# A change to a kernel

A Trainium2 kernel in raw Bass. Each change is traced through the code before it is run; then its result is given, and at the end why.

## The inputs

The reference program's inputs, by name, type and shape:

~~~text
L0_attn_x: float32 [4, 2048, 256]
L0_attn_qkv_w: float32 [256, 768]
L0_attn_qkv_b: float32 [768]
L0_attn_out_w: float32 [256, 256]
L0_attn_out_b: float32 [256]
L0_ffn_gate_w: float32 [16, 256]
L0_ffn_gate_bias: float32 [16]
L0_ffn_w1: float32 [16, 192, 256]
L0_ffn_w2: float32 [16, 256, 192]
L0_ffn_w3: float32 [16, 192, 256]
L0_ffn_ws1: float32 [192, 256]
L0_ffn_ws2: float32 [256, 192]
L0_ffn_ws3: float32 [192, 256]
L0_c: float32 [4, 256]
L0_wmod: float32 [256, 1536]
~~~

## The kernel

This version passes the check below. Parts that the changes do not touch are left out, as marked.

~~~python
from contextlib import ExitStack
import numpy as np
import concourse.bass as bass
from concourse import mybir
F32 = mybir.dt.float32
I32 = mybir.dt.int32
U32 = mybir.dt.uint32
BF16 = mybir.dt.bfloat16
ALU = mybir.AluOpType
ACT = mybir.ActivationFunctionType
AX = mybir.AxisListType
B, T, D, H, HD = 4, 2048, 256, 16, 16
N = B * T
NT = N // 128
E, I, G = 16, 192, 4
IH = I - 128
NE = E + 1
TOPK = 4
PARTS = 2
FIRST = (0, 32)
TILES = (32, 32)
MT = max(TILES)
NI = tuple(n * TOPK + E - 1 for n in TILES)
BIG = 1e30
EPS = 1e-5
XT, PT_, NP, XI, YG, RB, XQ, YO, OS = 3, 2, 9, 5, 3, 8, 6, 3, 3
OWN = 5
STEPS = [(c, kt) for c in range(4) for kt in range(4 * c + 4)]
W_PARTS = ((0, 3), (3, 6), (6, 9), (9, 12), (12, 15), (15, NE))
ROUTE_SLOTS = 167
LOADS = [(z, 64 * odd + row, odd, k, n) for odd in (0, 1)
         for z, row, k, n in ((0, 0, 0, 2), (0, 32, 0, 2), (1, 0, 0, 1), (1, 16, 0, 1), (1, 32, 1, 1), (1, 48, 1, 1))]
LOADS += [(z, 64 - 64 * odd + row, odd, k, 1) for odd in (0, 1) for z, row, k in ((0, 0, 2), (0, 16, 0), (1, 0, 0), (1, 16, 2))]
NL = len(LOADS)
class Arena:
    def __init__(self, nc, at, end=None):
        self.nc, self.at, self.end = nc, at, end
    def __call__(self, name, shape, dt):
        size = (int(np.prod(shape[1:])) * (2 if dt == BF16 else 4) + 31) // 32 * 32
        assert self.end is None or self.at + size <= self.end, name
        t = self.nc.alloc_sbuf_tensor_at(name, shape, dt, offset=self.at)
        self.at += size
        return t
class Sems(dict):
    def __init__(self, nc, ctx):
        self.nc, self.ctx = nc, ctx
    def __missing__(self, name):
        self[name] = self.ctx.enter_context(self.nc.semaphore(name))
        return self[name]
class Once:
    def __init__(self, eng):
        self.eng, self.seen = eng, {}
    def wait_ge(self, sem, value):
        if self.seen.get(sem.num, 0) < value:
            self.eng.wait_ge(sem, value)
            self.seen[sem.num] = value
class Order:
    def __init__(self):
        self.items, self.nth = [], {}
    def __call__(self, name, *at):
        seen = self.nth.setdefault(name, {})
        seen[at] = len(seen) + 1
        self.items.append((name, *at))
    def n(self, name, *at):
        return self.nth[name][at]
    def has(self, name, *at):
        return at in self.nth.get(name, {})
class Units:
    def __init__(self):
        self.count, self.names, self.bank, self.before = 0, [], {}, {}
        self.banks = [1, 7]
    def __call__(self, *item):
        n = len(self.banks)
        self.bank[item] = self.banks[self.count % n]
        self.before[item] = self.names[self.count - n] if self.count >= n else None
        self.names.append(item)
        self.count += 1
def max_items(g):
    for p in (0, 1):
        for t in range(16):
            for kc in range(t // 4 + 1):
                for j in (2 * p, 2 * p + 1):
                    yield ("max", g, j, t, kc)
def plan():
# ... lines 85 to 87 left out
    def unit(name, *at):
        if name in ("max", "nturn", "o_proj", "o_turn", "o_logits", "cnt"):
            u(name, *at)
        o(name, *at)
    for c in range(XT):
        o("x", c)
    o("norm", 0)
    o("mod")
    o("rows", 0)
    o("x", XT)
    o("turn", 0, 0)
    o("norm", 1)
# ... lines 100 to 103 left out
    def maximum(item):
        unit(*item)
        g, j, t, kc = item[1:]
        if (j % 2, t, kc) == (1, 15, 3):
            o("neg", g, j // 2)
            turns.append([3, ("nturn", g, j // 2)])
        else:
            for x in list(turns):
                x[0] -= 1
                if x[0] == 0:
                    turns.remove(x)
                    unit(*x[1])
# ... lines 116 to 132 left out
    def fill(c):
        nonlocal filled
        if c >= 8:
            filled += 1
            while len(early) > total - total * filled // 96:
                maximum(early.pop(0))
# ... lines 139 to 174 left out
    def tick():
        for x in list(late):
            x[0] -= 1
            if x[0] <= 0:
                late.remove(x)
                for item in x[1]:
                    o(*item)
    def project(b):
        stages = ("o_load", "o_proj", "o_x1", "o_stat", "o_h2", "o_turn", "o_logits")
        for it in range(16 + len(stages) - 1):
            for d in reversed(range(len(stages))):
                if 0 <= it - d < 16:
                    while stages[d] == "o_proj" and not o.has("pack", b, 3, (it - d) // 4):
                        yield
                    unit(stages[d], b, it - d)
                    yield
    def route(p):
        o("route0", p)
        while not o.has("o_logits", (FIRST[p] + TILES[p] - 1) // 16, 15):
            yield
        o("sge", p)
        for k in range(ROUTE_SLOTS):
            if k in (81, 82):
                unit("cnt", p, k - 81)
            o("route", p, k)
            yield
# ... lines 201 to 214 left out
    def chain(*gens):
        for f in gens:
            yield from f
    def drain(f):
        for _ in f:
            pass
    def pumped(pumps):
        for x in pumps:
            x[1] += x[2]
            while x[1] >= 1:
                x[1] -= 1
                next(x[0], None)
    pend = []
    def values(g, i):
        c, kt = STEPS[i]
        o("pv", g, i)
        if kt == 4 * c + 3:
            o("oc", g // 4, g % 4, c)
            late.append([6, [("inv", g // 4, g % 4, c)]])
            late.append([10, [("on", g // 4, g % 4, c)]])
            late.append([11, [("pack", g // 4, g % 4, c)]])
# ... lines 236 to 239 left out
    def maxima(upto):
        nonlocal done
        while done < upto:
            maximum(mu[done])
            done += 1
    def flat_turns():
        while turns:
            unit(*turns.pop(0)[1])
# ... lines 248 to 265 left out
        at = done
# ... lines 267 to 328 left out
    def shared_down():
        for b in range(B):
            for f in (0, 1):
                o("w2g", b, f)
                yield
# ... lines 334 to 336 left out
    def once(name, *at):
        while not o.has(name, *at):
            yield
# ... lines 340 to 347 left out
    for m in range(len(jobs) + 3):
# ... lines 349 to 365 left out
        if m < len(jobs):
            o("jin", m)
            if m + XQ - 1 < len(jobs):
                o("jload", m + XQ - 1)
        if 1 <= m <= len(jobs):
            o("jgate", m - 1)
# ... lines 372 to 376 left out
def program(nc, x, wqk, wv, bqk, bv, wo, ob, gw, gbias, w13, w2, cT, wmod, ropec, ropes, consts, fconst, out):
    def scratch(name, shape, dt=F32):
        return nc.dram_tensor(name, shape, dt, kind="Internal").ap()
# ... lines 380 to 388 left out
    with ExitStack() as ctx:
        s = Sems(nc, ctx)
        PB = ctx.enter_context(nc.psum_tensor("PB", [128, 8, 512], F32))
        A = Arena(nc, (int(nc.sbuf_base) + 31) // 32 * 32)
# ... lines 393 to 403 left out
        L = A("L", [128, NT, 16], F32)
# ... lines 405 to 410 left out
        FC = MT + NI[0] + 1 + 1 + 2 * E
        fc_s = A("fc_s", [128, FC], F32)
        osb = A("osb", [128, OS, 512], F32)
        d16 = A("d16", [128, 2, 16], F32)
        r16 = A("r16", [128, 2, 16], F32)
        rden = A("rden", [128, 2, 512], F32)
        xin = A("xin", [128, XI, 256], F32)
        xo = A("xo", [128, 2, 256], F32)
        h2t = A("h2t", [128, 3, 256], F32)
        lT = A("lT", [128, 2, 128], F32)
        gaB = A("gaB", [128, 256], F32)
        modB = A("modB", [128, 2, 256], F32)
        st6f = A("st6f", [128, 2, 6], F32)
        mvf = A("mvf", [128, 2, 2], F32)
        vef = A("vef", [128, 2], F32)
        rsf = A("rsf", [128, 2], F32)
        Rsg, Rsb, Rrk, Rcm, Rsa = (A(f"R{n}", [128, MT, 16], F32) for n in ("sg", "sb", "rk", "cm", "sa"))
        Rselb = A("Rselb", [128, MT, 16], BF16)
        Rwsum = A("Rwsum", [128, MT], F32)
        cnt, ntile, zidx, zpad = (A(f"R{n}", [128, 16], F32) for n in ("cnt", "ntile", "zidx", "zpad"))
        cend = A("cend", [128, 2, 16], F32)
        zidu = A("zidu", [128, PARTS, 16], U32)
        utri = A("utri", [128, 128], BF16)
        onesb = A("onesb", [128, 128], BF16)
        qo_at = A.at
        QO = A("QO", [128, 3, 4, T], BF16)
        ko_at = A.at
        KO = A("KO", [128, 3, 4, T], BF16)
        v_at = A.at
        V = A("V", [128, 2, 16, 68], F32)
        P = A("P", [128, NP, 2, 512], F32)
        ON = A("ON", [128, 2, T], F32)
        assert A.at <= int(nc.sbuf_usable_end)
        set2 = 2 * 4 * T * 2
        pools = [Arena(nc, nh_end, qo_at), Arena(nc, v_at + 16 * 68 * 4, int(nc.sbuf_usable_end))]
        one = 4 * T * 2
        late_pools = [Arena(nc, qo_at + one, qo_at + set2), Arena(nc, ko_at + one, ko_at + set2)]
        def A_(name, shape, dt, pools=pools):
            size = (int(np.prod(shape[1:])) * (2 if dt == BF16 else 4) + 31) // 32 * 32
            pool = next(p for p in [*pools, *late_pools] if p.at + size <= p.end)
            return pool(name, shape, dt)
        pt = [A_(f"pt{w}", [128, 3, 4, 512], BF16, late_pools) for w in range(PT_)]
        ta = A_("ta", [128, 2, 512], F32, late_pools)
        tb = A_("tb", [128, 2, 512], F32, late_pools)
        r = A_("r", [128, 2, 4, 512], F32)
        pe_at = next(p.at for p in pools if p.at + 16384 <= p.end)
        pe_ = A_("pe_", [128, 2, 4, 512], F32)
        wm_s = nc.alloc_sbuf_tensor_at("wm_s", [128, 2, 1536], F32, offset=pe_at)
        graw = nc.alloc_sbuf_tensor_at("graw", [4, 4, 256], F32, offset=pe_at + 12288)
        vst = A_("vst", [128, 2, 4, 4, 68], F32)
        xt = A_("xt", [128, XT, 4, 256], F32)
        xn = A_("xn", [128, 2, 4, 256], F32)
        hT = A_("hT", [128, 2, 2, 512], F32)
        rC = A_("rC", [128, T], F32)
        rS = A_("rS", [128, T], F32)
        cT_s = A_("cT_s", [128, 2, 4], F32)
        ce = A_("ce", [128, 2, 4], F32)
        cd = A_("cd", [128, 2, 4], F32)
        cr = A_("cr", [128, 2, 4], F32)
        sc = A_("sc", [128, 2, 4], F32)
        cons = A_("cons", [128, 2, 128], F32)
        gneg = A_("gneg", [4, 2, 256], F32)
        gsg = A_("gsg", [4, 2, 256], F32)
        wqk_s = A_("wqk_s", [128, 2, 512], F32)
        wv_s = A_("wv_s", [128, 2, 256], F32)
        bqk_s = A_("bqk_s", [128, 4], F32)
        bv_s = A_("bv_s", [128, 2], F32)
        bvB = A_("bvB", [128, 2, 128], F32)
        st6 = A_("st6", [128, 2, 4, 6], F32)
        mv = A_("mv", [128, 2, 4, 2], F32)
        ve = A_("ve", [128, 2, 4], F32)
        rstd = A_("rstd", [128, 2, 4], F32)
        assert ko_at - qo_at == 32 * 2 * I * 4 and NE <= 32
        W13 = nc.alloc_sbuf_tensor_at("W13", [128, 2, 32, 2 * I], F32, offset=qo_at)
        w_end = NE * 2 * I * 4
        xq3 = nc.alloc_sbuf_tensor_at("xq", [128, 3, 256], F32, offset=ko_at + w_end)
        xT = nc.alloc_sbuf_tensor_at("xT", [128, 2, 2, 128], F32, offset=ko_at + w_end + 3 * 256 * 4)
        assert w_end + 5 * 256 * 4 <= set2
        A.at = qo_at + w_end
        W2 = [A("W20", [128, NE, 256], F32)]
        GB = A("GB", [128, 4, 256], F32)
        assert A.at <= ko_at
        A.at = ko_at + w_end + 5 * 256 * 4
        W2.append(A("W21", [128, NE, 256], F32))
        assert A.at <= v_at
        A.at = v_at
        sl = A("sl", [128, 2, 256], F32)
        haT = A("haT", [128, 2, 2, 128], F32)
        yo2 = A("yo", [128, 2, 256], F32)
        ws = A("ws", [128, 2, 2, 2 * I], F32)
        yg = A("yg", [128, YG, 4, 256], F32)
        xq6 = A("xq6", [128, XQ - 3, 256], F32)
        W2S = [x[:, :, :].rearrange("p a (b c) -> p (a b) c", c=256) for x in (osb, rden)]
        yo = [yo2[:, 0], yo2[:, 1], mx[:, :, :, :].rearrange("p j t k -> p (j t k)")]
        xq = [*(xq3[:, k] for k in range(3)), *(xq6[:, k] for k in range(XQ - 3))]
        acc = A("acc", [128, MT, 256], F32)
        assert A.at <= int(nc.sbuf_usable_end)
        flat = {n: t[:, :, :].rearrange("p t e -> p (t e)") for n, t in (("sg", Rsg), ("rk", Rrk), ("sa", Rsa))}
        hs = [flat["sg"][:, 0:256], flat["sg"][:, 256:512], flat["rk"][:, 0:256]]
        zr = flat["sa"][:, 0:256]
        xch = x.rearrange("(c t p) d -> c p t d", t=4, p=128)
        def nb(step):
            c, kt = STEPS[step]
            q0 = max(c * 512, kt * 128)
            return (c + 1) * 512 - q0, q0 - c * 512
        def diag(step):
            return STEPS[step][1] >= 4 * STEPS[step][0]
        def chunk(g, i):
            return 4 * g + STEPS[i][0]
        def pbuf(g, i, p):
            return (2 * (40 * g + i) + p) % NP
        def pbuf_before(g, i, p):
            k = 2 * (40 * g + i) + p - NP
            return None if k < 0 else (k // 2 // 40, k // 2 % 40)
        def cut(g, i, p):
            return o.n("cut", g, i, p)
        n_cut = 0
        o.nth["cut"] = {}
        n_w = [0] * PT_
        w_done = {}
        n_lo = {"v": 0, "g": 0}
        lo_done = {}
        n_rows = {"w_x1": [0] * XI, "w_h2": [0] * 3, "l_xi": [0] * XI}
        rows_done = {}
        n_hs = {}
        n_y = {}
        y_last = {}
        n_out = [0] * YO
        out_done = {}
        n_xs = [0] * XI
        xs_done = {}
        hs_n = 0
        hs_slot, hs_done, s_done, s_last = {}, {}, {}, {}
        yg_n = 0
        yg_slot, yg_done = {}, {}
        n_yg = [0] * YG
        for name, *at in o.items:
            if name == "exp" and diag(at[1]):
                n_cut += 1
                o.nth["cut"][tuple(at)] = n_cut
            if name == "lo":
                c = at[0]
                n_w[c % PT_] += 12 * 16
                w_done[c] = n_w[c % PT_]
                on = "v" if c < OWN or c > 13 else "g"
                n_lo[on] += 1
                lo_done[c] = (s[f"lo_{on}"], n_lo[on])
# ... lines 558 to 596 left out
        def last_with(count, key):
            return count[key]
        freed = {}
        for item, before in u.before.items():
# ... lines 601 to 620 left out
        after = {item for item in o.items[start:] if item in u.bank}
# ... lines 622 to 624 left out
        def max_n(g, j):
            return o.n("max", g, j, 15, 3)
        pv_last = {g: o.n("pv", g, 39) for g in range(16)}
        n_logits = o.nth["o_logits"]
        def t_x1(i):
            return s[f"w_x1{i % XI}"], rows_done["w_x1", i]
        def t_h2(i):
            return s[f"w_h2{i % 3}"], rows_done["w_h2", i]
# ... lines 633 to 635 left out
        def _(sync):
# ... lines 637 to 639 left out
            def load_x(c):
                sync.dma_start(xt[:, c % XT], xch[c]).then_inc(s[f"l_x{c % XT}"], 16)
            def load_xi(b, t):
                i = 16 * b + t
                sync.dma_start(xin[:, i % XI], x[128 * i:128 * i + 128, :]).then_inc(s[f"l_xi{i % XI}"], 16)
            for name, *at in o.items:
                if name == "x":
                    (c,) = at
                    if c >= XT:
                        q.wait_ge(s["xn"], c - XT + 1)
                    load_x(c)
                    if c == 0:
# ... lines 652 to 662 left out
                elif name == "gates":
                    q.wait_ge(s["gate"], 8)
                    sync.dma_start(mod_d.rearrange("n b d -> b n d"), graw[:, :, :]).then_inc(s["w_mod"], 16)
                elif name == "vstore":
                    (c,) = at
                    q.wait_ge(s["vb"], 2 * c + 2)
                    sync.dma_start(v_d[c // 4].rearrange("g p t e -> p g t e")[:, :, 4 * (c % 4):4 * (c % 4) + 4, :],
                                   vst[:, c % 2]).then_inc(s[f"w_v{c % 2}"], 16)
                elif name == "lo":
                    (c,) = at
                    w, b, tok = c % PT_, c // 4, (c % 4) * 512
                    q.wait_ge(*lo_done[c])
                    for z in (0, 1):
                        for k in range(3):
                            for half in (0, 1):
                                sync.dma_start(parts_d[b, :, z, k, 8 * half:8 * half + 8, tok:tok + 512],
                                               pt[w][:, k, 2 * z + half, :]).then_inc(s[f"w_p{w}"], 16)
                elif name == "loadg":
                    g, part = at
                    b, h0, k3 = g // 4, 4 * (g % 4), (g + 2) % 3
                    if g == 0:
                        for c in (1, 2, 3):
                            q.wait_ge(s[f"w_p{c % PT_}"], w_done[c])
                    elif g > 2:
                        q.wait_ge(s["pv"], pv_last[g - 3])
# ... lines 688 to 699 left out
                elif name == "attend":
                    for w in range(PT_):
                        q.wait_ge(s[f"w_p{w}"], n_w[w])
                    for k in (0, 1):
                        q.wait_ge(s[f"w_v{k}"], 8 * 16)
                    q.wait_ge(s["w_mod"], 16)
                    for p in (0, 1):
# ... lines 707 to 719 left out
                elif name == "oc":
# ... lines 721 to 723 left out
                    if n >= 2:
                        q.wait_ge(s["rd"], n - 1)
                    sync.dma_start(d16[:, k, :], osb[16:113:32, n % OS, :].rearrange("p (a f) -> p a f", f=16)).then_inc(s[f"l_d{k}"], 16)
                elif name == "inv":
                    b, gi, c = at
# ... lines 729 to 737 left out
                elif name == "pack":
# ... lines 739 to 743 left out
                    for j in range(4):
                        row = 64 * (gi % 2) + 16 * j
                        sync.dma_start(ON[row:row + 16, gi // 2, 512 * c:512 * c + 512],
                                       osb[32 * j:32 * j + 16, n % OS, :]).then_inc(s[f"w_on{n % OS}"], 16)
                elif name == "o_load":
                    b, t = at
# ... lines 750 to 756 left out
                    if i >= XI:
                        q.wait_ge(s["xn2"], i - XI + 1)
                        q.wait_ge(*t_x1(i - XI))
                    load_xi(b, t)
                elif name == "o_x1":
                    b, t = at
                    i = 16 * b + t
                    q.wait_ge(s["x1"], i + 1)
                    sync.dma_start(x1_d[128 * i:128 * i + 128, :], xin[:, i % XI]).then_inc(s[f"w_x1{i % XI}"], 16)
                elif name == "o_h2":
                    b, t = at
# ... lines 768 to 788 left out
                elif name == "jload":
                    (n,) = at
                    kind, p, i = jobs[n]
                    q.wait_ge(s["pv"], pv_last[14 if n < 3 else 15])
                    if n >= XQ:
                        q.wait_ge(s["jt"], n - XQ + 1)
                    if kind == "s":
                        q.wait_ge(*t_h2(i))
                        sync.dma_start(xq[n % XQ], h2_d[128 * i:128 * i + 128, :]).then_inc(s[f"l_q{n % XQ}"], 16)
                    else:
                        for k in range(3):
                            q.wait_ge(s[f"w_s{p}{k}"], s_last[p, k])
                        sync.dma_start(xq[n % XQ], xg_d[p][128 * i:128 * i + 128, :]).then_inc(s[f"l_q{n % XQ}"], 16)
                elif name == "xload":
                    (i,) = at
                    if i >= XI:
                        q.wait_ge(s["res"], i - XI + 1)
                    else:
                        q.wait_ge(s["xn2"], NT)
                        for k in range(XI):
                            q.wait_ge(*t_x1(NT - 1 - k))
                    q.wait_ge(*t_x1(i))
                    sync.dma_start(xin[:, i % XI], x1_d[128 * i:128 * i + 128, :]).then_inc(s[f"l_x1{i % XI}"], 16)
                elif name == "jdown":
                    (n,) = at
                    kind, p, i = jobs[n]
                    if kind == "x":
                        q.wait_ge(s["yo"], o.n("jdown", n))
                        sync.dma_start(y_d[p][128 * i:128 * i + 128, :], yo[n % YO]).then_inc(y_last[n][0], 16)
                elif name == "fin":
                    (i,) = at
                    n = sum(NI) + i
                    q.wait_ge(s["yo"], n + 1)
                    sync.dma_start(out[128 * i:128 * i + 128, :], yo[n % YO]).then_inc(y_last[n][0], 16)
                elif name == "second":
                    q.wait_ge(s["pv"], pv_last[15])
# ... lines 825 to 828 left out
        def _(pe):
# ... lines 830 to 832 left out
            def expert(n):
                kind, p, i = jobs[n]
                if kind != "x":
                    return slice(E, E + 1)
                if (p, i) not in regs:
                    k = min(RB, NI[p] + 1 - i)
                    half = i // RB % 2 * RB
                    pe.load(pe_regs[half:half + k], tile_e[p][:, i:i + k])
                    for j in range(k):
                        regs[p, i + j] = pe.snap(pe_regs[half + j], min_val=0, max_val=E)
                return bass.ds(regs[p, i], 1)
            for name, *at in o.items:
# ... lines 845 to 884 left out
                elif name == "v":
                    c, i = at
                    if i % 2 == 0:
                        if 2 * c + i // 2:
                            q.wait_ge(s["vb"], 2 * c + i // 2)
                        else:
                            q.wait_ge(s["gate"], 8)
                    for f in (0, 1):
                        mm = pe.matmul(PB[:, 6, 256 * (i % 2):256 * (i % 2) + 256], hT[:, c % 2, f, 128 * i:128 * i + 128],
# ... lines 894 to 1013 left out
                elif name == "jin":
                    (n,) = at
                    k = n % 2
                    q.wait_ge(s[f"l_q{n % XQ}"], 16 * (n // XQ + 1))
                    if n >= 2:
                        q.wait_ge(s["xT"], n - 1)
# ... lines 1020 to 1040 left out
                elif name == "jdown":
# ... lines 1042 to 1047 left out
                    else:
                        for wait in done_before:
                            q.wait_ge(*wait)
                    q.wait_ge(s["p0"], 3 if kind == "x" else 3 + 2 * B)
                    for f in (0, 1):
                        w = W2[f][:, expert(n), :] if kind == "x" else W2S[f][:, i // 16, :]
# ... lines 1054 to 1056 left out
        def _(dve):
# ... lines 1058 to 1071 left out
            for lo, v, cols in ((0, 0, 0), (0, 1, 64), (64, 0, 0), (64, 1, 64)):
                half = slice(lo, lo + 64)
                dve.tensor_copy(pick[half, v, cols:cols + 64], cons[half, 0, lo:lo + 64]).then_inc(s["c_k"], 1)
                dve.tensor_copy(tri[half, v, cols:cols + 64], cons[half, 1, lo:lo + 64]).then_inc(s["c_k"], 1)
            dve.tensor_copy(tri[0:64, 0, 64:128], cons[0:64, 1, 64:128]).then_inc(s["c_k"], 1)
            step = [0]
# ... lines 1078 to 1087 left out
                def prev():
                    if step[0]:
                        q.wait_ge(s["rt"], step[0])
                def done(ins):
                    step[0] += 1
                    ins.then_inc(s["rt"], 1)
                def tt(out, a, b, op):
                    prev()
                    done(dve.tensor_tensor(out, a, b, op))
                def ts(out, a, s1, s2, op0, op1=None):
                    prev()
                    if op1 is None:
                        done(dve.tensor_scalar(out, a, s1, s2, op0))
                    else:
                        done(dve.tensor_scalar(out, a, s1, s2, op0, op1))
                def stt(out, a, scalar, b, op0, op1):
                    prev()
                    done(dve.scalar_tensor_tensor(out=out, in0=a, scalar=scalar, in1=b, op0=op0, op1=op1))
                def cp(out, a):
                    prev()
                    done(dve.tensor_copy(out, a))
                def fill(out, value):
                    prev()
                    done(dve.memset(out, value))
                def add_up(out, a):
                    prev()
                    done(dve.tensor_reduce(out, a, AX.X, ALU.add))
                def ranks(vals, rank, tmp, n):
                    for d in range(1, n):
                        tt(tmp[:, :, 0:n - d], vals[:, :, 0:n - d], vals[:, :, d:n], ALU.is_ge)
                        yield
                        tt(rank[:, :, d:n], rank[:, :, d:n], tmp[:, :, 0:n - d], ALU.add)
                        yield
                        stt(rank[:, :, 0:n - d], rank[:, :, 0:n - d], 1.0, tmp[:, :, 0:n - d], ALU.add, ALU.subtract)
                        yield
# ... lines 1123 to 1245 left out
            for name, *at in o.items:
                item = (name, *at)
                if name == "norm":
                    (c,) = at
                    z = c % 2
                    q.wait_ge(s[f"l_x{c % XT}"], 16 * (c // XT + 1))
                    for i in range(4):
                        dve.bn_stats(st6[:, z, i, :], xt[:, c % XT, i, :]).then_inc(s["ln"], 1)
                    q.wait_ge(s["ln"], 9 * c + 4)
                    for i in range(4):
# ... lines 1256 to 1273 left out
                elif name == "gates":
                    gate, two = graw[:, 0:2, :], PB[0:4, 6, :].rearrange("p (n d) -> p n d", d=256)
                    q.wait_ge(s["m_gate"], 1)
                    dve.tensor_copy(gate, PB[0:4, 1, :].rearrange("p (n d) -> p n d", d=256)).then_inc(s["gate"], 1)
                    dve.tensor_copy(graw[:, 2, :], two[:, 0, :]).then_inc(s["gate"], 1)
                    dve.tensor_scalar(graw[:, 3, :], two[:, 1, :], 1.0, None, ALU.add).then_inc(s["gate"], 1)
                    q.wait_ge(s["gate"], 1)
                    dve.tensor_scalar(gneg[:, :, :], gate, -1.0, None, ALU.mult).then_inc(s["gate"], 1)
                    dve.tensor_scalar(gsg[:, :, :], gate, 0.0, 2.0, ALU.is_ge, ALU.mult).then_inc(s["gate"], 1)
                    q.wait_ge(s["gate"], 5)
                    dve.tensor_tensor(gneg[:, :, :], gate, gneg[:, :, :], ALU.max).then_inc(s["gate"], 1)
                    q.wait_ge(s["gate"], 6)
                    dve.tensor_scalar(gneg[:, :, :], gneg[:, :, :], 0.25, None, ALU.max).then_inc(s["gate"], 1)
                    q.wait_ge(s["gate"], 7)
                    dve.scalar_tensor_tensor(out=gate, in0=gsg[:, :, :], scalar=-1.0, in1=gneg[:, :, :], op0=ALU.add,
                                             op1=ALU.mult).then_inc(s["gate"], 1)
                    q.wait_ge(s["m_bv"], 1)
                    q.wait_ge(s["l_o"], 48)
                    dve.tensor_tensor(obB[:, :], obB[:, :], PB[:, 7, 256:512], ALU.add).then_inc(s["obB"], 1)
                elif name == "rot":
                    c, z, half = at
                    tok = (c % 4) * 512
                    C, S = rC[:, tok:tok + 512], rS[:, tok:tok + 512]
# ... lines 1297 to 1308 left out
                elif name == "lo" and (at[0] < OWN or at[0] > 13):
                    (c,) = at
                    w = c % PT_
                    q.wait_ge(s["p_mid"], c + 1)
                    dve.tensor_tensor(pt[w][:, 2], pe_[:, c % 2], pt[w][:, 1], ALU.subtract).then_inc(s["lo_v"], 1)
                elif name == "max":
                    g, j, t, kc = at
# ... lines 1316 to 1324 left out
                elif name == "nturn":
# ... lines 1326 to 1331 left out
                    q.wait_ge(s["nh"], n)
                    dve.tensor_tensor(nh[:, p, 1, :], PB[0:32, bank, 0:128], nh[:, p, 0, :], ALU.subtract).then_inc(s["nl"], 1)
                elif name == "attend":
                    q.wait_ge(s["mx"], max_n(0, 3))
# ... lines 1336 to 1359 left out
                elif name == "o_stat":
# ... lines 1361 to 1363 left out
                    q.wait_ge(s["x1"], i + 1)
                    dve.bn_stats(st6f[:, k], xin[:, i % XI]).then_inc(s["ln2"], 1)
                    q.wait_ge(s["ln2"], 3 * i + 1)
                    if i >= 2:
# ... lines 1368 to 1395 left out
                elif name == "w2g":
                    b, f = at
                    q.wait_ge(s["l_gb"], 16)
                    q.wait_ge(s["l_ew2"], 16 * 6)
                    for n in range(64 - OS, 64):
                        q.wait_ge(*packed[n])
                    dve.tensor_tensor(W2S[f][:, b, :], W2[f][:, E, :], GB[:, b, :], ALU.mult).then_inc(s["p0"], 1)
                elif name == "comb":
                    p, t, j = at
                    i, k, n = FIRST[p] + t, t % YG, o.n(*item)
                    if j == 1:
                        q.wait_ge(s["c0"], o.n("first", p, t))
                    else:
                        q.wait_ge(s["cb"], n - 1)
                    dve.scalar_tensor_tensor(out=acc[:, t, :], in0=yg[:, k, j, :], scalar=wts[:, i, j:j + 1], in1=acc[:, t, :],
# ... lines 1411 to 1416 left out
                elif name == "res":
                    p, t = at
                    i = FIRST[p] + t
                    q.wait_ge(s["gm"], o.n("gated", p, t))
                    q.wait_ge(s[f"l_x1{i % XI}"], xs_done[i])
                    dve.tensor_tensor(acc[:, t, :], acc[:, t, :], xin[:, i % XI], ALU.add).then_inc(s["res"], 1)
                elif name == "jgate":
                    (n,) = at
# ... lines 1425 to 1430 left out
                elif name == "jdown" and at[0] >= NI[0]:
                    (n,) = at
                    k, bank, (kind, p, i) = n % YO, 4 + n % 2, jobs[n]
                    q.wait_ge(s["dn"], n + 1)
                    q.wait_ge(*y_last[n - YO])
                    q.wait_ge(s["yo"], NI[0])
                    if kind == "x":
                        dve.tensor_copy(yo[k], PB[:, bank, 0:256]).then_inc(s["yo"], 1)
                    else:
                        q.wait_ge(s["res"], o.n("res", p, i - FIRST[p]))
                        dve.tensor_tensor(yo[k], PB[:, bank, 0:256], acc[:, i - FIRST[p], :], ALU.add).then_inc(s["yo"], 1)
        @block.scalar
        def _(act):
            q = Once(act)
            act_regs = [act.alloc_register(f"weights{j}") for j in range(2 * RB)]
            of = {}
            q.wait_ge(s["l_mod"], 32)
            act.activation(ce[:, :, :], cT_s[:, :, :], ACT.Exp, scale=-1.0).then_inc(s["c_exp"], 1)
            for name, *at in o.items:
                item = (name, *at)
                if name == "turn":
                    c, f = at
                    b, z = c // 4, c % 2
                    q.wait_ge(s["tp"], 2 * c + f + 1)
                    q.wait_ge(s["c_m"], 2)
                    if c >= 2:
                        q.wait_ge(s["v"], 2 * c - 2)
                    act.activation(hT[:, z, f, :], PB[:, 0, :], ACT.Identity, bias=mT[:, f, b:b + 1],
                                   scale=mT[:, 2 + f, b:b + 1]).then_inc(s["hT"], 1)
                elif name == "vb":
                    c, z = at
                    q.wait_ge(s["v"], 2 * c + z + 1)
                    q.wait_ge(s["c_p"], 1)
                    if c >= 2:
                        q.wait_ge(s[f"w_v{c % 2}"], 16 * (c // 2))
                    for i in (2 * z, 2 * z + 1):
                        ins = act.activation(vst[:, c % 2, :, i, :].rearrange("p g (h d) -> p g h d", d=17)[:, :, :, 0:16],
                                             PB[:, 6, 256 * (i % 2):256 * (i % 2) + 256].rearrange("p (g h d) -> p g h d", g=4, d=16),
                                             ACT.Copy)
                    ins.then_inc(s["vb"], 1)
                elif name == "hi":
                    (c,) = at
                    w = c % PT_
                    q.wait_ge(s["rsum"], 4 * c + 4)
                    if c >= PT_:
                        q.wait_ge(s[f"w_p{w}"], w_done[c - PT_])
                    act.activation(pt[w][:, 0], r[:, c % 2], ACT.Copy).then_inc(s["p_hi"], 1)
                elif name == "lo":
                    (c,) = at
                    q.wait_ge(s["p_rest"], c + 1)
                    act.activation(pt[c % PT_][:, 1], pe_[:, c % 2], ACT.Copy).then_inc(s["p_mid"], 1)
                elif name == "attend":
                    q.wait_ge(s["rsum"], 64)
                    q.wait_ge(s["rot"], 64)
                    q.wait_ge(s["xn"], 16)
                    q.wait_ge(s["qk"], 64)
                    q.wait_ge(s["lo_v"], n_lo["v"])
                    q.wait_ge(s["lo_g"], n_lo["g"])
                    q.wait_ge(s["w_mod"], 16)
                elif name == "exp":
                    g, i, p = at
                    n, c0 = nb(i)
                    q.wait_ge(s["st"], 2 * o.n(*item))
                    before = pbuf_before(g, i, p)
                    if before is not None:
                        q.wait_ge(s["pv"], o.n("pv", *before))
                    act.activation(P[:, pbuf(g, i, p), :, 0:n], PB[:, 2 * p:2 * p + 2, 0:n], ACT.Exp, scale=0.25).then_inc(s["exp"], 1)
                elif name == "oc":
                    b, gi, c = at
                    n = 4 * (4 * b + gi) + c
                    q.wait_ge(s["pv"], o.n("pv", 4 * b + gi, STEPS.index((c, 4 * c + 3))))
                    if n >= OS:
                        q.wait_ge(*packed[n - OS])
                    act.activation(osb[:, n % OS], PB[:, 7, :], ACT.Copy).then_inc(s["oc"], 1)
                elif name == "o_turn":
                    b, t = at
                    i = 16 * b + t
                    q.wait_ge(s["o_turn"], i + 1)
                    if i:
                        q.wait_ge(s["logits"], i)
                    act.activation(lT[:, :, :], PB[:, u.bank[item], 0:256].rearrange("p (f q) -> p f q", f=2),
                                   ACT.Copy).then_inc(s["lT"], 1)
                elif name == "sge":
                    (p,) = at
                    q.wait_ge(s["L"], FIRST[p] + TILES[p])
                    if p:
                        q.wait_ge(s["w_t0"], 16)
                        q.wait_ge(s["w_z0"], 16 * E)
                        for k in range(3):
                            q.wait_ge(s[f"w_s0{k}"], s_last[0, k])
                    act.activation(Rsg[:, 0:TILES[p], :], L[:, FIRST[p]:FIRST[p] + TILES[p], :], ACT.Exp, scale=-1.0).then_inc(s["sge"], 1)
                elif name == "w2":
                    q.wait_ge(s["exp"], 1280)
                    for lo, hi in ((0, 6), (6, 12), (12, NE)):
                        for f in (0, 1):
                            act.dma_start(W2[f][0:(128, IH)[f], lo:hi], w2[128 * f:128 * f + (128, IH)[f], lo:hi]).then_inc(s["l_ew2"], 16)
                elif name == "first":
                    p, t = at
                    i, k = FIRST[p] + t, t % YG
                    q.wait_ge(s[f"l_yg{k}"], yg_done[p, t])
                    q.wait_ge(s["routed"], p + 1)
                    if p:
                        q.wait_ge(s["yo"], sum(NI) + t + 1)
                    else:
                        q.wait_ge(s["proj"], 64)
                    act.activation(acc[:, t, :], yg[:, k, 0, :], ACT.Identity, scale=wts[:, i, 0:1]).then_inc(s["c0"], 1)
                elif name == "jdown" and at[0] < NI[0]:
                    (n,) = at
                    k = n % YO
                    q.wait_ge(s["dn"], n + 1)
                    if n >= YO:
                        q.wait_ge(*y_last[n - YO])
                    else:
                        q.wait_ge(s["nm"], 32)
                    act.activation(yo[k], PB[:, 4 + n % 2, 0:256], ACT.Copy).then_inc(s["yo"], 1)
                elif name == "jw":
                    (n,) = at
# ... lines 1548 to 1550 left out
                    if n >= 2:
                        q.wait_ge(s["gu"], n - 1)
                    else:
                        q.wait_ge(s["pv"], pv_last[15])
                    if (p, i) not in of:
                        m, half = min(RB, NI[p] + 1 - i), i // RB % 2 * RB
                        act.load(act_regs[half:half + m], tile_e[p][:, i:i + m])
                        for j in range(m):
                            of[p, i + j] = act.snap(act_regs[half + j], min_val=0, max_val=E)
                    act.activation(ws[:, k], W13[:, :, bass.ds(of[p, i], 1), :].rearrange("p f o c -> p f (o c)"), ACT.Copy).then_inc(s["ws"], 1)
                elif name == "jin":
                    (n,) = at
                    k = n % 2
                    q.wait_ge(s["jt"], n + 1)
                    if n >= 2:
                        q.wait_ge(s["gu"], n - 1)
                    act.activation(xT[:, k], PB[:, k, 0:256].rearrange("p (f q) -> p f q", f=2), ACT.Copy).then_inc(s["xT"], 1)
                elif name == "jgate":
                    (n,) = at
                    k = n % 2
                    q.wait_ge(s["gu"], n + 1)
                    if n >= 2:
                        q.wait_ge(s["ha"], n - 1)
                    else:
                        q.wait_ge(s["pv"], pv_last[15])
                    act.activation(sl[:, k], PB[:, 2 + k, 0:256], ACT.Silu).then_inc(s["sl"], 1)
        @block.gpsimd
        def _(pool):
            q = Once(pool)
            pool.memset(vst[:, :, :, :, :], 1.0).then_inc(s["c_p"], 1)
            q.wait_ge(s["c_p"], 1)
            pool.memset(KO[96:98, 2, 0:4:2, :], 1.0).then_inc(s["c_p"], 1)
            pool.memset(KO[32:34, 2, 1:4:2, :], 1.0).then_inc(s["c_p"], 1)
            q.wait_ge(s["c_p"], 3)
            for name, *at in o.items:
                item = (name, *at)
                if name == "norm":
                    (c,) = at
                    z = c % 2
                    q.wait_ge(s["ln"], 9 * c + 9)
                    q.wait_ge(s["c_k"], 5)
                    pool.tensor_tensor(rstd[:, z, :], ve[:, z, :], mhalf[:, :], ALU.pow).then_inc(s["rs"], 1)
                elif name == "gates":
                    q.wait_ge(s["l_o"], 48)
                    pool.tensor_copy(bvB[:, :, :], bv_s[:, :].unsqueeze(2).broadcast_to([128, 2, 128])).then_inc(s["bvB"], 1)
                elif name == "rot":
                    c, z, half = at
                    q.wait_ge(s["rot"], 4 * c + 2 * z + half + 1)
                    if c >= 2:
                        q.wait_ge(s["p_rest"], c - 1)
                    pool.tensor_tensor(r[:, c % 2, 2 * z + half, :], ta[:, half], tb[:, half],
                                       (ALU.subtract, ALU.add)[half]).then_inc(s["rsum"], 1)
                elif name == "hi":
                    (c,) = at
                    q.wait_ge(s["p_hi"], c + 1)
                    q.wait_ge(s["rsum"], 4 * c + 4)
                    q.wait_ge(s["m_gate"], 1)
                    q.wait_ge(s["w_mod"], 16)
                    if c >= 2:
                        q.wait_ge(*lo_done[c - 2])
                    pool.tensor_tensor(pe_[:, c % 2], r[:, c % 2], pt[c % PT_][:, 0], ALU.subtract).then_inc(s["p_rest"], 1)
                elif name == "lo" and not (at[0] < OWN or at[0] > 13):
                    (c,) = at
                    w = c % PT_
                    q.wait_ge(s["p_mid"], c + 1)
                    pool.tensor_tensor(pt[w][:, 2], pe_[:, c % 2], pt[w][:, 1], ALU.subtract).then_inc(s["lo_g"], 1)
                elif name == "nturn":
                    g, p = at
                    k3 = (g + 2) % 3
                    q.wait_ge(s["nl"], o.n(*item))
                    q.wait_ge(s[f"l_g{k3}"], 16 * NL * (g // 3 + 1))
                    for j in (0, 1):
                        for k in (0, 1):
                            row = (96, 32)[j] + k
                            pool.dma_start(QO[row:row + 1, k3, 2 * p + j, :].rearrange("o (t q) -> o t q", q=128),
                                           nh[16 * j:16 * j + 16, p, k, :]).then_inc(s[f"w_nm{p}"], 16)
                elif name == "attend":
                    q.wait_ge(s["rot"], 64)
                    q.wait_ge(s["hT"], 32)
                    q.wait_ge(s["vb"], 32)
                    q.wait_ge(s["p_mid"], 16)
                    q.wait_ge(s["lo_v"], n_lo["v"])
                    q.wait_ge(s["lo_g"], n_lo["g"])
                    q.wait_ge(s["rsum"], 64)
                    q.wait_ge(s["w_mod"], 16)
                elif name == "route0" and at[0] == 0:
                    pool.memset(onesb[:, :], 1.0).then_inc(s["utri"], 1)
                    q.wait_ge(s["utri"], 1)
                    pool.affine_select(out=utri[:, :], in_=onesb[:, :], compare_op=ALU.is_gt, fill=0.0, base=0, pattern=[[1, 128]],
                                       channel_multiplier=-1).then_inc(s["utri"], 1)
                elif name == "exp" and diag(at[1]):
                    g, i, p = at
                    k = pbuf(g, i, p)
                    q.wait_ge(s["exp"], o.n(*item))
                    pool.affine_select(out=P[:, k, :, 0:128], in_=P[:, k, :, 0:128], compare_op=ALU.is_ge, fill=0.0, base=0,
                                       pattern=[[0, 2], [1, 128]], channel_multiplier=-1).then_inc(s["cut"], 1)
                elif name == "on":
                    b, gi, c = at
                    n = 4 * (4 * b + gi) + c
                    q.wait_ge(s["oc"], n + 1)
                    q.wait_ge(s[f"l_rd{n % 2}"], 64 * (n // 2 + 1))
                    pool.tensor_tensor(osb[:, n % OS], osb[:, n % OS], rden[:, n % 2], ALU.mult).then_inc(s["on"], 1)
                elif name == "o_x1":
                    b, t = at
                    i = 16 * b + t
                    q.wait_ge(s["xo"], i + 1)
                    q.wait_ge(s["l_mods"], 32 * (b + 1))
                    pool.tensor_tensor(xo[:, i % 2], xo[:, i % 2], gaB[:, :], ALU.mult).then_inc(s["xg"], 1)
                    q.wait_ge(s["xg"], i + 1)
                    q.wait_ge(s[f"l_xi{i % XI}"], rows_done["l_xi", i])
                    pool.tensor_tensor(xin[:, i % XI], xo[:, i % 2], xin[:, i % XI], ALU.add).then_inc(s["x1"], 1)
                elif name == "o_stat":
                    b, t = at
# ... lines 1664 to 1666 left out
                    if i >= 2:
                        q.wait_ge(s["xn2"], i - 1)
                    pool.tensor_tensor(rsf[:, k:k + 1], vef[:, k:k + 1], mhalf[:, 0:1], ALU.pow).then_inc(s["rs2"], 1)
                elif name == "o_h2":
                    b, t = at
                    i = 16 * b + t
                    q.wait_ge(s["xn2"], i + 1)
                    q.wait_ge(s["l_mods"], 32 * (b + 1))
                    pool.tensor_tensor(h2t[:, i % 3], h2t[:, i % 3], modB[:, 1], ALU.mult).then_inc(s["md2"], 1)
                    q.wait_ge(s["md2"], i + 1)
                    pool.tensor_tensor(h2t[:, i % 3], h2t[:, i % 3], modB[:, 0], ALU.add).then_inc(s["h2"], 1)
                elif name == "zero":
                    (p,) = at
                    q.wait_ge(s["routed"], p + 1)
                    pool.memset(zr, 0.0).then_inc(s["zr"], 1)
                elif name == "zpad":
                    p, z = at
                    q.wait_ge(s["zr"], p + 1)
                    q.wait_ge(s[f"w_t{p}"], 16)
                    pool.indirect_dma_start(xg_d[p][:, :], bass.IndirectOffsetOnAxis(zidu[:, p, z:z + 1], 0), zr,
                                            None).then_inc(s[f"w_z{p}"], 16)
                elif name == "scat":
# ... lines 1689 to 1691 left out
                    q.wait_ge(s[f"l_hs{k}"], hs_done[p, t])
                    pool.indirect_dma_start(xg_d[p][:, :], bass.IndirectOffsetOnAxis(sidu[:, i, j:j + 1], 0), hs[k],
                                            None).then_inc(s[f"w_s{p}{k}"], 16)
                elif name == "yg":
# ... lines 1696 to 1700 left out
                    if t >= YG:
                        q.wait_ge(s["cb"], o.n("comb", p, t - YG, TOPK - 1))
                    elif p:
                        q.wait_ge(s["cb"], o.n("comb", p - 1, TILES[p - 1] - 1, TOPK - 1))
# ... lines 1705 to 1707 left out
def tables():
# ... lines 1709 to 1723 left out
    return np.ascontiguousarray(np.tile(c, (16, 1))), np.ascontiguousarray(np.tile(s, (16, 1))), cons, fcon
def kernel(L0_attn_x, L0_attn_qkv_w, L0_attn_qkv_b, L0_attn_out_w, L0_attn_out_b, L0_ffn_gate_w, L0_ffn_gate_bias,
# ... lines 1726 to 1759 left out
    args = {n: nc.dram_tensor(f"in_{n}", v.shape, mybir.dt.from_np(v.dtype), kind="ExternalInput").ap()
            for n, v in arrays.items()}
    args["out"] = nc.dram_tensor("out_0", (N, D), F32, kind="ExternalOutput").ap()
# ... lines 1763 to 1766 left out
~~~

## The check

Each version is built for the chip and then run in the instruction-level simulator with its race detector on. The run must end, and the outputs must be finite and agree with the reference within bounds. A version can fail by a data race, a semaphore race, a deadlock, NaN or inf, wrong values, a read of memory that it has not written, or a refusal by the build. The simulator fills memory that was never written with NaN and refuses most reads of bytes that still belong to an earlier tile. The race detector takes semaphore waits and drains, with what follows from them, as order. Queue order serves between TensorE's matmuls and transposes, except in the row-tile case below; on another engine it does not order a compute instruction's write after an earlier compute instruction's read, whatever the distance. It also counts as data races, when nothing orders them, two engines on one PSUM bank and 32-partition quadrant, reads included; two matmuls from different row tiles of one tiling mode into one bank and quadrant; and two Pool instructions in which different Q7 cores both read or both write the same 16 partitions, the cores being counted from each operand's start partition. A wait on an engine's compute instruction covers its earlier compute instructions. Most reads of SBUF or PSUM bytes last written under another tensor's name are refused, padding included.

## Change 1, to the kernel above

~~~diff
--- before.py
+++ after.py
@@ -23,7 +23,7 @@
 NI = tuple(n * TOPK + E - 1 for n in TILES)
 BIG = 1e30
 EPS = 1e-5
-XT, PT_, NP, XI, YG, RB, XQ, YO, OS = 3, 2, 9, 5, 3, 8, 6, 3, 3
+XT, PT_, NP, XI, YG, RB, XQ, YO, OS = 3, 3, 9, 5, 3, 8, 6, 3, 3
 OWN = 5
 STEPS = [(c, kt) for c in range(4) for kt in range(4 * c + 4)]
 W_PARTS = ((0, 3), (3, 6), (6, 9), (9, 12), (12, 15), (15, NE))
@@ -449,14 +449,17 @@
             size = (int(np.prod(shape[1:])) * (2 if dt == BF16 else 4) + 31) // 32 * 32
             pool = next(p for p in [*pools, *late_pools] if p.at + size <= p.end)
             return pool(name, shape, dt)
-        pt = [A_(f"pt{w}", [128, 3, 4, 512], BF16, late_pools) for w in range(PT_)]
+        pt = [A_(f"pt{w}", [128, 3, 4, 512], BF16, late_pools if w < 2 else pools) for w in range(PT_)]
         ta = A_("ta", [128, 2, 512], F32, late_pools)
         tb = A_("tb", [128, 2, 512], F32, late_pools)
-        r = A_("r", [128, 2, 4, 512], F32)
+        r_at = next(p.at for p in pools if p.at + 8192 <= p.end)
+        r = A_("r", [128, 4, 512], F32)
         pe_at = next(p.at for p in pools if p.at + 16384 <= p.end)
         pe_ = A_("pe_", [128, 2, 4, 512], F32)
         wm_s = nc.alloc_sbuf_tensor_at("wm_s", [128, 2, 1536], F32, offset=pe_at)
         graw = nc.alloc_sbuf_tensor_at("graw", [4, 4, 256], F32, offset=pe_at + 12288)
+        gneg = nc.alloc_sbuf_tensor_at("gneg", [4, 2, 256], F32, offset=r_at)
+        gsg = nc.alloc_sbuf_tensor_at("gsg", [4, 2, 256], F32, offset=r_at + 2048)
         vst = A_("vst", [128, 2, 4, 4, 68], F32)
         xt = A_("xt", [128, XT, 4, 256], F32)
         xn = A_("xn", [128, 2, 4, 256], F32)
@@ -469,8 +472,6 @@
         cr = A_("cr", [128, 2, 4], F32)
         sc = A_("sc", [128, 2, 4], F32)
         cons = A_("cons", [128, 2, 128], F32)
-        gneg = A_("gneg", [4, 2, 256], F32)
-        gsg = A_("gsg", [4, 2, 256], F32)
         wqk_s = A_("wqk_s", [128, 2, 512], F32)
         wv_s = A_("wv_s", [128, 2, 256], F32)
         bqk_s = A_("bqk_s", [128, 4], F32)
@@ -1474,12 +1475,14 @@
                     q.wait_ge(s["rsum"], 4 * c + 4)
                     if c >= PT_:
                         q.wait_ge(s[f"w_p{w}"], w_done[c - PT_])
-                    act.activation(pt[w][:, 0], r[:, c % 2], ACT.Copy).then_inc(s["p_hi"], 1)
+                    act.activation(pt[w][:, 0], r[:, :, :], ACT.Copy).then_inc(s["p_hi"], 1)
                 elif name == "lo":
                     (c,) = at
                     q.wait_ge(s["p_rest"], c + 1)
                     act.activation(pt[c % PT_][:, 1], pe_[:, c % 2], ACT.Copy).then_inc(s["p_mid"], 1)
                 elif name == "attend":
+                    for k in (0, 1):
+                        q.wait_ge(s[f"w_v{k}"], 8 * 16)
                     q.wait_ge(s["rsum"], 64)
                     q.wait_ge(s["rot"], 64)
                     q.wait_ge(s["xn"], 16)
@@ -1596,9 +1599,11 @@
                 elif name == "rot":
                     c, z, half = at
                     q.wait_ge(s["rot"], 4 * c + 2 * z + half + 1)
-                    if c >= 2:
-                        q.wait_ge(s["p_rest"], c - 1)
-                    pool.tensor_tensor(r[:, c % 2, 2 * z + half, :], ta[:, half], tb[:, half],
+                    if c:
+                        q.wait_ge(s["p_rest"], c)
+                    else:
+                        q.wait_ge(s["gate"], 8)
+                    pool.tensor_tensor(r[:, 2 * z + half, :], ta[:, half], tb[:, half],
                                        (ALU.subtract, ALU.add)[half]).then_inc(s["rsum"], 1)
                 elif name == "hi":
                     (c,) = at
@@ -1608,7 +1613,7 @@
                     q.wait_ge(s["w_mod"], 16)
                     if c >= 2:
                         q.wait_ge(*lo_done[c - 2])
-                    pool.tensor_tensor(pe_[:, c % 2], r[:, c % 2], pt[c % PT_][:, 0], ALU.subtract).then_inc(s["p_rest"], 1)
+                    pool.tensor_tensor(pe_[:, c % 2], r[:, :, :], pt[c % PT_][:, 0], ALU.subtract).then_inc(s["p_rest"], 1)
                 elif name == "lo" and not (at[0] < OWN or at[0] > 13):
                     (c,) = at
                     w = c % PT_
~~~

### Trace

1. The hunks, in order:
   - `PT_` goes from 2 to 3. This moves most `c % PT_` slots and adds semaphore `w_p2`.
   - `pt2` is placed in `pools`, while `pt0` and `pt1` stay in `late_pools`.
   - `r` loses its parity dimension and goes from 16384 to 8192 bytes. `r_at` is recorded first.
   - `gneg` and `gsg` move to `r_at` and `r_at + 2048`, and their own allocations go.
   - ScalarE `hi` reads the single `r`.
   - ScalarE `attend` adds waits on `w_v0` and `w_v1` for 128.
   - Pool `rot` waits `p_rest >= c`, or `gate >= 8` for c = 0, and writes the single `r`.
   - Pool `hi` reads the single `r`.

2. Space. `pt` is 3*4*512*2 = 12288 bytes. `one` is 4*2048*2 = 16384. `pt0` and `ta` (4096) fill the first late pool exactly, and `pt1` and `tb` fill the second. The new `pt2` costs 12288. The savings are 8192 from `r` and 2*2048 from `gneg`/`gsg`, also 12288, so growth is zero. Placement can still fragment: pool 0 now holds 12288 + 8192 + 16384 = 36864 before `vst` (8704), against 32768 before. `nh_end` and some tensors are set in left-out lines, so pool 0's length cannot be formed. Small tensors follow and can use the tail of either pool. No refusal follows from the printed lines.

3. Is `r_at` really the address of `r`? `r_at` takes the first pool with 8192 bytes free, and `r` needs 4*512*4 = 8192, so the same pool and offset are chosen. `gneg` is 2*256*4 = 2048 and `gsg` the same, ending at `r_at + 4096`, inside `r` and clear of `pe_`. `graw` and `wm_s` stay under `pe_`.

4. Do `gneg`/`gsg` collide with `r`? They are written and read in VectorE `gates`. The last reader is the `scalar_tensor_tensor` that makes `gate` 8. Pool `rot` for c = 0 waits `gate >= 8` before its first write, which orders the earlier VectorE instructions too. `Once` keeps that for z, half = 0..1. `r` is then read only as `r`: four `rot` writes fill all four rows, and `hi` waits `rsum >= 4c + 4`. The name rule is met.

5. Can that `gate` wait deadlock? It would if VectorE placed `gates` behind a `rot` that needs `rsum`. The order of `gates` against `rot(0)` is in left-out lines. PE `v` for chunk 0 also waits `gate >= 8`, and Pool `hi(0)` waits `m_gate` and `w_mod`, so chunk 0 already depended on the gates soon after. No cycle shows.

6. Reuse of the single `r`. For c = 1, Pool waits `p_rest >= 1`, raised by Pool `hi(0)`, which read `r` and had itself waited `p_hi >= 1`, the ScalarE read. Both readers are covered. For c = 8 the value is 8, after `hi(7)`; for c = 15 it is 15, after `hi(14)`. Data order is sound. The cycle question is whether the plan emits `rot(c)` ahead of `hi(c-1)` on Pool; then Pool would wait for its own later increment. The chunk plan is left out, so this remains a possibility without evidence.

7. Slots of `pt`. ScalarE `hi(3)` writes `pt0` after `w_p0 >= w_done[0]` = 192. `hi(8)` writes `pt2` after `w_done[5]` = 384, and `hi(15)` writes `pt0` after `w_done[12]` = 960. The previous writes of rows 1 and 2 and Pool's read of row 0 precede those stores: sync `lo` waits `lo_done[c]`, which follows `p_mid` and `p_rest`. Each chunk issues 2*3*2 = 12 DMAs, matching `12 * 16`. No later store to the same slot can fill a wait early, since its `lo` follows the `hi` that waited.

8. `loadg` for g = 0 needs chunks 0..3. The loop over c = 1, 2, 3 now waits `w_p1 >= 192`, `w_p2 >= 192` and `w_p0 >= 384`. The last covers chunks 0 and 3 together, so the constant tuple still serves at three slots. Every batch is covered at `attend` by `for w in range(PT_)`.

9. `pe_` keeps two buffers. Pool `hi(c)` waits `lo_done[c-2]`, whose instruction read the same half. `lo_v` and `lo_g` counts depend on `OWN`, not `PT_`, so they are unchanged.

10. What reuses the bytes of moved tensors? `vst` may now land in pool 1, under `P`. The first `exp` on ScalarE would then overwrite bytes that `vstore` DMAs read. The added waits take 8*16 = 128 on each of `w_v0` and `w_v1`: chunks 0, 2..14 and 1, 3..15, eight each. Closed.

11. `pt2` starts at `nh_end`, so osb or its neighbours may lie over it. Its last reader is the store of c = 14, with `w_p2` ending at 960. Does the first writer follow? Sync waits all of `w_p0..2` at `attend` before it loads d16, xin and the later inputs. ScalarE `oc` for n = 0 writes `osb` after `pv` of step 3; its own `attend` has no `w_p2` wait. The order must come through PE: the scores of g = 0 need rows that the sync `attend` loop `for p in (0, 1)` or others deliver, and those lines are left out. If that loop gives PE its data, the store is ordered before `oc`; otherwise this is a race. This is the most exposed place.

12. Other writers over pool 0: VectorE reaches `L` and xo only in the projection, after `pack` and sync loads that follow sync `attend`. Pool `on` waits `l_rd`, loaded after that point. These are closed.

13. Operand legality: `r[:, :, :]` is [128, 4, 512], matching `pt[w][:, 0]` and `pe_[:, c % 2]`. Pool touches only SBUF. The Pool `hi` tensor pair spans all partitions from 0, the same core split.

14. Weighing: the counts, the three-slot rotation, the single `r` and the aliasing all close on printed lines. The riskiest new access is ScalarE `oc` over bytes of `pt2`, expected to be ordered by sync's `for w in range(PT_)` wait before the loads that the attention depends on. A data race there is the main alternative, and a Pool ordering deadlock comes second. The forecast is a pass, with moderate confidence.

Verdict before the run: it passes the check (chance of passing: 66 in 100).

### Result

The version failed with a data race.

~~~text
RaceCondition: Single-core race (core 0)
WRITE(osb_66) without proper synchronization with prior op READ(pt2_102) that updates w_p2 to 848, but this WRITE only waited on w_p2 >= 768. The prior op is SDMA packets on HWDGE queue of SP (qSPDynamicHW) engines 0,1,2,3,4,5,6,7,8,9,10,11,12,13,14,15 (#257 on engine 0).
Prior Instruction I-455 :  SP DMACopy out=[dt.bfloat16@qk_parts_set+9503744:[[196608, 16], [2048, 8], [1, 512]]] in=[dt.bfloat16@pt2_102_set+4096:[[6144, 128], [1, 1], [1, 512]]] queue=qSPDynamicHW mode=Copy oob_is_err=True cce_op=AluOpType.bypass single_packet=False ant_dge_precooked=False  update:S[w_p2]+=16
Current Instruction I-43268 : ACT Activation wait:S[pv]>=4 out=[dt.float32@osb_66_set:[[1536, 128], [1, 512]]] in=[dt.float32@PB_set+3584:[[4096, 128], [1, 512]], 0, 1, 0] func=ActivationFunctionType.Copy  update:S[oc]++1
~~~

## Trying a fix

Step 11 found this: I-455 is chunk 14's fifth store from `pt2` (768 + 80 = 848), while ScalarE `oc` (I-43268), writing `osb`, has only `hi(14)`'s wait for 768. ScalarE's `attend` must wait for every `w_p` total, ahead of all its later writes.

~~~diff
--- before.py
+++ after.py
@@ -1484,4 +1484,6 @@
                     for k in (0, 1):
                         q.wait_ge(s[f"w_v{k}"], 8 * 16)
+                    for w in range(PT_):
+                        q.wait_ge(s[f"w_p{w}"], n_w[w])
                     q.wait_ge(s["rsum"], 64)
                     q.wait_ge(s["rot"], 64)
~~~

The three waits cover 1152, 960 and 960, so every store out of `pt` has finished before the first `oc`. Sync already waits for the same totals at its own `attend`, and ScalarE's `hi` and `lo` should precede its `attend`, so no cycle is expected. The remaining risk is a second race over moved tensors such as `vst`, reached by VectorE or Pool, whose `attend` waits differ. A pass is likely. Chance of passing: 80 in 100.

The patched version passed the check.

The run confirms that the added waits remove the reported race and that no second fault or deadlock follows; nothing was run on a chip. It removes the fault and keeps the whole change, though it orders more than the fault needs. The places of ScalarE's `hi`, `lo` and `attend` before its first `oc` lie in left-out lines of the plan; the pass bears out the order that the try expected. "must wait for every `w_p` total" is too strong: only `w_p2` guards `pt2`, and a wait for 960 just before the first `oc` would order the reported pair. Placed at `attend`, the waits also hold ScalarE's first `exp`.

## Why change 1 failed

The deciding rule is in the message and the Trainium skill's DMA page: a DMA's completion semaphore at its full count shows that the DMA is finished. Within one ring a later packet's write also comes after an earlier packet's read, but the run found no order of either kind between this store and `oc`. `lo_v` and `lo_g` show that row 2 was computed, not that it was stored. Before the change both `pt` buffers lay in `late_pools`, inside `QO` and `KO`, apart from `osb`. A chip has the same unordered pair and could store `osb` values into `parts_d`.

The trace in hindsight. Step 11 noted "its own `attend` has no `w_p2` wait", and then step 14 took the order as "expected to be ordered by sync's `for w in range(PT_)` wait". That wait holds back sync. It helps ScalarE only if something issued after it reaches PE before the fourth `pv`, which was assumed. Step 14 also says that "the aliasing" closes on printed lines; for `pt2` and `osb` it does not.

Printed code pointed the other way. The printed waits of `loadg` for g = 0 ask only for chunks 1, 2 and 3 (`w_p2` at 192), so they carry no order from chunk 14. The change itself added `w_v0` and `w_v1` waits to ScalarE `attend`, for DMA readers of `vst`, but none for the DMA readers of `pt2`.

The counts in steps 7 and 8 are right. Step 7's 960 is for `w_p0`; step 11's 960 for `w_p2` against ScalarE's last wait of 768 was the missing comparison. The Pool deadlock left open in step 6 did not occur: the patched version keeps those lines and passes.

To carry over. When a staging buffer that DMAs read is moved under a tensor that another engine writes later, compare the final value of the store semaphore with the highest value that engine has waited for. Where that value is too low, the order has to come by a chain that reaches the writer: from another engine's wait for the stores, or from the completion of a later DMA whose writes follow the stores' reads in the same rings.
